# A change to a kernel

A Trainium2 kernel in raw Bass. Each change is traced through the code before it is run; then its result is given, and at the end why.

## The inputs

From the reference program:

~~~python
kernel_name = 'mk_seq_preln_d1_jaxref_r8_d16aee'
_drawn_inputs = setup_inputs
def setup_inputs(seed: int=0):
    np.random.seed(seed)
    _w = jnp.asarray
    def _L0_attn_setup():
        import jax, jax.numpy as jnp
        import numpy as np
        LN_EPS = 1e-05
        def _phi(x):
            return jax.nn.elu(x) + 1.0
        key = jax.random.key(seed)
        ks = jax.random.split(key, 5)
        B, N, D = (4, 1024, 128)
        s = 1.0 / np.sqrt(D)
        return {'H': jax.random.normal(ks[0], (B, N, D), dtype=jnp.float32), 'W_qkv': jax.random.normal(ks[1], (3 * D, D), dtype=jnp.float32) * s, 'b_qkv': jax.random.normal(ks[2], (3 * D,), dtype=jnp.float32) * 0.01, 'W_proj': jax.random.normal(ks[3], (D, D), dtype=jnp.float32) * s, 'b_proj': jax.random.normal(ks[4], (D,), dtype=jnp.float32) * 0.01, 'gamma': jnp.ones((D,), dtype=jnp.float32), 'beta': jnp.zeros((D,), dtype=jnp.float32)}
    _L0_attn_in = _L0_attn_setup()
    def _L0_ffn_setup():
        import jax, jax.numpy as jnp
        import numpy as np
        D_MODEL = 128
        HIDDEN = 512
        N_EXPERTS = 8
        TOP_K = 2
        key = jax.random.key(seed)
        k_x, k_r, k_w1, k_w2 = jax.random.split(key, 4)
        x = jax.random.normal(k_x, (2, 128, D_MODEL), dtype=jnp.float32)
        Wr = jax.random.normal(k_r, (D_MODEL, N_EXPERTS), dtype=jnp.float32) * 0.02
        W1 = jax.random.normal(k_w1, (N_EXPERTS, D_MODEL, HIDDEN), dtype=jnp.float32) * 0.02
        W2 = jax.random.normal(k_w2, (N_EXPERTS, HIDDEN, D_MODEL), dtype=jnp.float32) * 0.02
        return {'x': x, 'Wr': Wr, 'W1': W1, 'W2': W2}
    _L0_ffn_in = _L0_ffn_setup()
    _d = {'L0_attn_H': _L0_attn_in['H'], 'L0_attn_W_qkv': _L0_attn_in['W_qkv'], 'L0_attn_b_qkv': _L0_attn_in['b_qkv'], 'L0_attn_W_proj': _L0_attn_in['W_proj'], 'L0_attn_b_proj': _L0_attn_in['b_proj'], 'L0_attn_gamma': _L0_attn_in['gamma'], 'L0_attn_beta': _L0_attn_in['beta'], 'L0_ffn_Wr': _L0_ffn_in['Wr'], 'L0_ffn_W1': _L0_ffn_in['W1'], 'L0_ffn_W2': _L0_ffn_in['W2']}
    _x0 = _d['L0_attn_H']
    _d['L0_attn_H'] = jax.random.normal(jax.random.fold_in(jax.random.key(seed), 1), (16, 256, 128), dtype=_x0.dtype)
    del _x0
    return _d
def setup_inputs(seed=0):
    import zlib
    import numpy as np
    out = dict(_drawn_inputs(seed))
    spreads = {'L0_attn_gamma': (1.0, 0.2), 'L0_attn_beta': (0.0, 0.1)}
    factors = {'L0_ffn_Wr': 4.756, 'L0_ffn_W1': 4.547, 'L0_ffn_W2': 4.492}
    for name, (base, spread) in spreads.items():
        noise = np.random.default_rng([zlib.crc32(name.encode()), seed]).standard_normal(out[name].shape)
        drawn = base * np.exp(spread * noise) if base else spread * noise
        out[name] = jnp.asarray(drawn.astype(out[name].dtype))
    for name, factor in factors.items():
        out[name] = (out[name] * factor).astype(out[name].dtype)
    return out
~~~

## The kernel

This version passes the check below. Parts that the changes do not touch are left out, as marked.

~~~python
from contextlib import ExitStack
import concourse.bass as bass
from concourse import mybir
ALU = mybir.AluOpType
ACT = mybir.ActivationFunctionType
AX = mybir.AxisListType
F32 = mybir.dt.float32
F16 = mybir.dt.float16
BF16 = mybir.dt.bfloat16
I32 = mybir.dt.int32
P = 128
LN_EPS = 1e-5
DEN_MIN = 1e-6
NEG_HUGE = -3.0e38
# ... lines 15 to 18 left out
        self.least = unroll * (j if isinstance(j, int) else j_min) + c
    def slot(self, k):
        return self.c % k
# ... lines 22 to 25 left out
def build(nc, x, wqkv_t, b_all, wproj_t, gamma, beta, w_router, w1, w2, out):
    D = wproj_t.shape[0]
    TOK = x.shape[0] * x.shape[1] * x.shape[2] // D
    E = w_router.shape[1]
    HID = w1.shape[1] // E
    HEADS = 16
    HD = D // HEADS
    CH = HID // P
    TB = 2
    SEQ = TB * P
    NB = TOK // SEQ
    VW = D + HEADS
    UB = 4
    PT = 2 * TB
    REGION = TOK + P
    ROW = D + 4
# ... lines 42 to 45 left out
    assert D == P and NB % UB == 0 and HID % P == 0
    R = SEQ // HEADS
    assert R == HEADS == 16
    rows_dram = nc.dram_tensor("expert_rows", [E * REGION, ROW], F32, kind="Internal").ap()
    with ExitStack() as ctx:
        def sb(name, shape, dt=F32):
            return ctx.enter_context(nc.sbuf_tensor(name, shape, dt))
# ... lines 53 to 55 left out
            return ctx.enter_context(nc.semaphore(name))
        wqkv = sb("wqkv", [P, 3 * D])
        wproj = sb("wproj", [P, D])
        wproj_mean = sb("wproj_mean", [P, 1])
        wproj2 = sb("wproj2", [P, 2, D])
        wr = sb("wr", [P, E])
        wr_c = sb("wr_c", [P, E])
        w1_sb = sb("w1_sb", [P, E * HID])
# ... lines 64 to 69 stand in the diff
        bias_s = sb("bias_s", [P, 5 * D])
        bias3 = sb("bias3", [P, 5 * D], BF16)
        bias_h = sb("bias_h", [P, 5 * D], BF16)
        bias_m = sb("bias_m", [P, 5 * D], BF16)
        ones_b = sb("ones_b", [P, 4 * P], BF16)
        ones_h = sb("ones_h", [P, P], F16)
        before = sb("before", [P, P], F16)
        ident = sb("ident", [P, P])
# ... lines 78 to 80 left out
        first_key = sb("first_key", [P, PT, E])
# ... lines 82 to 87 left out
        pad_rows = sb("pad_rows", [P, ROW])
        x_sb = sb("x_sb", [P, NB, SEQ])
        stat1 = sb("stat1", [P, 2, TB, 6])
        moments = sb("moments", [P, 2, 3, TB, 2])
        nb1 = sb("nb1", [P, 2, TB])
        rp1 = sb("rp1", [P, 2, TB])
        xn = sb("xn", [P, 2, TB, D])
        xx = sb("xx", [P, 2, TB, D])
# ... lines 96 to 101 stand in the diff
        v_sb = sb("v_sb", [P, 2, TB, VW])
        kv_sb = sb("kv_sb", [P, 2, VW])
        den = sb("den", [P, 2, TB, HEADS])
        rden = sb("rden", [P, 2, TB, HEADS])
        attn = sb("attn", [P, 2, HD, 2 * HEADS])
        regrouped = sb("regrouped", [P, 2, TB, HD, R])
        attnT = sb("attnT", [P, 2, SEQ])
        x1T = sb("x1T", [P, 2, SEQ])
        squares = sb("squares", [P, 2, TB, D], BF16)
        rows = sb("rows", [P, UB, TB, ROW])
        stat3 = sb("stat3", [P, 2, TB, 6])
        logits = sb("logits", [P, PT, E])
        top1 = sb("top1", [P, PT])
        is_top = sb("is_top", [P, PT, E])
        key = sb("key", [P, PT, E])
        top_key = sb("top_key", [P, PT])
        chosen = sb("chosen", [P, PT, E], F16)
        rest = sb("rest", [P, PT, E])
        top2 = sb("top2", [P, PT])
        diff = sb("diff", [P, PT])
        gap = sb("gap", [P, PT])
        exp_gap = sb("exp_gap", [P, PT])
        gate_den = sb("gate_den", [P, PT])
        n_chosen = sb("n_chosen", [P, E])
        seen = sb("seen", [P, E], F16)
        pos_sel = sb("pos_sel", [P, PT, E])
        pos = sb("pos", [P, 2, PT], I32)
# ... lines 129 to 149 left out
        bank = [ps(f"bank{i}", [P, 512]) for i in range(8)]
        xnT_ps = bank[0][:, 0:SEQ]
        attnT_ps = bank[1][:, 0:SEQ]
        x1T_ps = bank[1][:, SEQ:2 * SEQ]
        sum_ps = bank[2][:, 0:VW]
        q_ps = bank[3][:, 0:SEQ]
        kv_ps = bank[4][:, :].rearrange("p (t c) -> p t c", t=TB)
        num_ps = bank[5][:, 0:TB * VW].rearrange("p (t c) -> p t c", t=TB)
        proj_ps = [bank[6 + h][:, :].rearrange("p (t k c) -> p t k c", t=TB, k=2) for h in range(2)]
        logit_ps = bank[2][:, 256:256 + PT * E].rearrange("p (t e) -> p t e", t=PT)
        rank_ps = bank[2][:, 320:320 + PT * E].rearrange("p (t e) -> p t e", t=PT)
        count_ps = bank[2][:, 384:384 + E]
        wr_mean_ps = bank[7][:, 0:E]
        got_ps = [bank[0 + h][:, 0:P] for h in range(2)]
# ... lines 164 to 170 stand in the diff
            "xn_done", "xx_done", "resid_done", "xnT_in_ps", "xnT_done", "q_in_ps", "kv_in_ps",
            "expk_done", "v_done", "expq_done", "phik_done", "phiq_done", "sum_in_ps",
            "kvsum_done", "num_in_ps", "den_done", "rden_done", "attn_done", "regrouped_done",
            "attnT_in_ps", "attnT_done", "proj_in_ps", "moments2_done", "x1_done", "x1T_in_ps",
            "x1T_done", "stats3_done", "row_tail_done",
            "logits_in_ps", "logits_read", "top1_done", "is_top_done", "key_done",
            "top_key_done", "chosen_done", "rest_done", "top2_done", "diff_done", "gap_done",
            "exp_gap_done", "gate_den_done", "n_chosen_done", "ranks_in_ps", "pos_sel_done",
            "seen_done", "pos_done", "counts_in_ps", "table_step", "table_done",
# ... lines 180 to 182 left out
        rows_free = [sem(f"rows_free{h}") for h in range(UB)]
        got_in = [sem(f"got_in{h}") for h in range(UT)]
        out_done = [sem(f"out_done{h}") for h in range(UT)]
        BUSY_AT_START, BUSY_AT_END, BUSY_BETWEEN = 12, 8, 11
        X_CHUNKS = [(0, 1), (1, 2), (2, 4), (4, NB)]
        def pass_1(eng, step):
            def peeled(s):
                def at(lag):
                    return Item(UB, (s - lag) // UB, (s - lag) % UB) if 0 <= s - lag < NB else None
                step(s, at)
            first = 2 * UB
            for s in range(first):
                peeled(s)
            with eng.Fori(first // UB, NB // UB) as j:
                for u in range(UB):
                    step(u, lambda lag: Item(UB, j, u - lag, first // UB))
# ... lines 199 to 224 left out
        def _(sp):
# ... lines 226 to 229 left out
            sp.dma_start(wqkv[:, :], wqkv_t).then_inc(S["weights_in"], 16)
            load_x(1)
            load_x(2)
            sp.dma_start(wproj[:, :], wproj_t).then_inc(S["weights_in"], 16)
            sp.dma_start(wr[:, :], w_router).then_inc(S["weights_in"], 16)
            load_x(3)
            sp.dma_start(w1_sb[:, :], w1).then_inc(S["ffn_in"], 16)
            sp.dma_start(w2_sb[:, :], w2).then_inc(S["ffn_in"], 16)
            sp.wait_ge(S["table_done"], 1)
            for h in range(UB):
                sp.wait_ge(rows_free[h], 16 * (1 + TB * (NB // UB)))
            def step(at):
                t = at(0)
                if t is not None:
                    row = sp.value_load(tile_row[0:1, bass.ds(t.n, 1)], min_val=0, max_val=E * REGION - P)
# ... lines 245 to 252 left out
        def _(pool):
# ... lines 254 to 256 left out
            g.iota(pad_rows[:, TOKEN:TOKEN + 1].bitcast(I32), pattern=[[1, 1]], base=TOK,
                   channel_multiplier=1).then_inc(S["pool_const"], 1)
            g.memset(neg_half[:, :], -0.5)
            g.memset(averaging[:, :], 1.0 / P)
            g.memset(ident[:, :], 0.0).then_inc(S["mask_step"], 1)
            pool.wait_ge(S["mask_step"], 2)
            g.affine_select(out=ident[:, :], in_=ident[:, :], compare_op=ALU.not_equal, fill=1.0,
                            base=0, pattern=[[-1, P]], channel_multiplier=1).then_inc(S["pool_const"], 1)
# ... lines 265 to 271 left out
            for m, pat in parts:
                g.affine_select(out=m, in_=m, compare_op=ALU.is_ge, fill=0.0, base=HD - 1,
                                pattern=[[-a, n] for a, n in pat], channel_multiplier=-1)\
                 .then_inc(S["pool_const"], 1)
            def more_constants():
# ... lines 277 to 295 left out
                g.iota(tile_end[:, :], pattern=[[P, NT]], base=P, channel_multiplier=0,
                       allow_small_or_imprecise_dtypes=True).then_inc(S["pool_const"], 1)
# ... lines 298 to 302 left out
            def scatter(b, last, tile):
                g.indirect_dma_start(
# ... lines 305 to 308 left out
                 .then_inc(rows_free[(b.c - (not last)) % UB], 16)
# ... lines 310 to 319 left out
            def step(u, at):
                b1, b2, b5, b6, b7, b8 = at(1), at(2), at(5), at(6), at(7), at(8)
# ... lines 322 to 324 left out
                if lo < hi:
                    pool.wait_ge(S["eps_added"], u_count(b1, b5, b6))
# ... lines 327 to 332 left out
                if b6 is not None:
                    if b6.least == 0:
                        pool.wait_ge(S["pool_const"], 5)
                    g.tensor_copy(rows[:, b6.slot(UB), :, TOKEN].bitcast(I32),
                                  token_no[:, bass.ds(TB * b6.n, TB)])
                    pool.wait_ge(S["rstd_done"], u_count(b1, b5, b6))
# ... lines 339 to 343 left out
                if b2 is not None:
                    h = b2.slot(2)
                    if b2.least == 0:
                        pool.wait_ge(S["affine_in"], 32)
                    pool.wait_ge(S["xx_done"], b2.n + 1)
# ... lines 349 to 363 left out
        def _(pe):
            t_ = nc.tensor
            def keep_busy(n, out):
                for _ in range(n):
                    t_.matmul(out, ones_b[:, 0:P], ones_b[:, :], start=True, stop=True)
            pe.wait_ge(S["ones_ready"], 1)
            keep_busy(BUSY_AT_START, bank[5][:, :])
            pe.wait_ge(S["pool_const"], 2)
            def step(u, at):
                b1, b2, b3, b4, b5, b6 = at(1), at(2), at(3), at(4), at(5), at(6)
                closes = b6 is not None and b6.c % 2 == 1
                n = pair(b6) if closes else None
                if b3 is not None:
                    h = b3.slot(2)
                    pe.wait_ge(S["phik_done"], b3.n + 1)
                    pe.wait_ge(S["v_done"], b3.n + 1)
                    if closes:
                        pe.wait_ge(S["logits_read"], n + 1)
                    for t in range(TB):
                        mm = t_.matmul(sum_ps, phi_k[:, h, t, :], v_sb[:, h, t, :],
                                       start=t == 0, stop=t == TB - 1)
                    mm.then_inc(S["sum_in_ps"], 1)
                if b2 is not None:
# ... lines 387 to 393 stand in the diff
                        mm = t_.matmul(kv_ps[:, t, :], xnT[:, h, P * t:P * t + P], wqkv[:, D:3 * D],
                                       start=False, stop=True)
                    mm.then_inc(S["kv_in_ps"], 1)
                if b4 is not None:
                    h = b4.slot(2)
                    pe.wait_ge(S["regrouped_done"], b4.n + 1)
                    for t in range(TB):
# ... lines 401 to 434 stand in the diff
                              start=True, stop=False)
                    for t in range(PT - 1):
                        t_.matmul(rank_ps[:, t + 1:PT, :], ones_h[:, :],
                                  chosen[:, t:t + 1, :].to_broadcast([P, PT - 1 - t, E]),
# ... lines 439 to 444 stand in the diff
                    if b4.least == 0:
                        pe.wait_ge(S["proj_const"], 2)
                        pe.wait_ge(S["router_const"], 1)
                    for t in range(TB):
                        t_.matmul(proj_ps[h][:, t, :, :], ones_b[:, 0:P], bias3[:, 3 * D:5 * D],
                                  start=True, stop=False)
                        mm = t_.matmul(proj_ps[h][:, t, :, :], attnT[:, h, P * t:P * t + P], wproj2[:, :, :],
                                       start=False, stop=True)
                    mm.then_inc(S["proj_in_ps"], 1)
                if b5 is not None:
                    h = b5.slot(2)
                    pe.wait_ge(S["x1T_done"], b5.n + 1)
                    if closes:
                        pe.wait_ge(S["pos_sel_done"], n + 1)
                    for t in range(TB):
                        mm = t_.matmul(logit_ps[:, TB * h + t, :], x1T[:, h, P * t:P * t + P], wr_c[:, :],
                                       start=True, stop=True)
                    mm.then_inc(S["logits_in_ps"], 1)
                if b1 is not None:
                    h = b1.slot(2)
                    pe.wait_ge(S["xn_done"], b1.n + 1)
                    for t in range(TB):
                        mm = t_.transpose(xnT_ps[:, P * t:P * t + P], xn[:, h, t, :], ident[:, :])
                    mm.then_inc(S["xnT_in_ps"], 1)
                    if b1.least == 0:
                        pe.wait_ge(S["weights_in"], 48)
                        t_.matmul(wr_mean_ps, averaging[:, :], wr[:, :], start=True, stop=True)\
                          .then_inc(S["router_mean_in_ps"], 1)
            pass_1(pe, step)
            pe.wait_ge(S["seen_done"], NB // 2)
            pe.wait_ge(S["pos_sel_done"], NB // 2)
            t_.matmul(count_ps, ones_h[:, :], seen[:, :], start=True, stop=True).then_inc(S["counts_in_ps"], 1)
            pe.wait_ge(S["ffn_in"], 32)
            pe.wait_ge(S["table_done"], 1)
            keep_busy(BUSY_BETWEEN, bank[7][:, :])
            def step(at):
                t3, t4, t5 = at(3), at(4), at(5)
                if t3 is not None:
                    h = t3.slot(2)
                    pe.wait_ge(S["got_n_done"], t3.n + 1)
                    t_.transpose(got_ps[h], got_n[:, h, :], ident[:, :]).then_inc(S["got_in_ps"], 1)
                if t4 is not None:
# ... lines 487 to 489 left out
                    for c in range(CH):
                        mm = t_.matmul(hid_ps[h][:, c, :], w1_tile[:, h, P * c:P * c + P], got_T[:, h, :],
                                       start=True, stop=True)
                    mm.then_inc(S["hid_in_ps"], 1)
                if t5 is not None:
# ... lines 495 to 497 left out
                    if t5.least >= 2:
                        pe.wait_ge(S["done_ready"], t5.n - 1)
                    for c in range(CH):
                        mm = t_.matmul(y_ps[h], hid[:, h, c, :], w2_sb[:, bass.ds(expert * HID + P * c, P)],
                                       start=c == 0, stop=c == CH - 1)
                    mm.then_inc(S["y_in_ps"], 1)
            pass_2(pe, step)
        @block.scalar
# ... lines 506 to 511 stand in the diff
                b1, b2, b4, b5, b6 = at(1), at(2), at(4), at(5), at(6)
                if b2 is not None:
                    h = b2.slot(2)
                    for t in range(TB):
# ... lines 516 to 533 stand in the diff
                if b1 is not None:
                    h = b1.slot(2)
                    act.wait_ge(S["nb1_done"], b1.n + 1)
                    for t in range(TB):
                        i = a.activation(xn[:, h, t, :], x_tile(b1, t), ACT.Identity,
                                         bias=nb1[:, h, t:t + 1], scale=moments[:, u % 2, 0, t, 1:2])
                    i.then_inc(S["xn_done"], 1)
                if b6 is not None and b6.c % 2 == 1:
                    act.wait_ge(S["gap_done"], pair(b6) + 1)
                    a.activation(exp_gap[:, :], gap[:, :], ACT.Exp).then_inc(S["exp_gap_done"], 1)
                if b4 is not None:
                    h = b4.slot(2)
                    act.wait_ge(S["proj_in_ps"], b4.n + 1)
                    for t in range(TB):
                        i = a.activation(squares[:, h, t, :], proj_ps[h][:, t, 0, :], ACT.Square, scale=D ** -0.5,
                                         accum_out=moments[:, (u + 1) % 2, 1, t, 1:2])
                    i.then_inc(S["moments2_done"], 1)
                if b1 is not None:
                    act.wait_ge(S["xnT_in_ps"], b1.n + 1)
                    a.copy(xnT[:, b1.slot(2), :], xnT_ps).then_inc(S["xnT_done"], 1)
            pass_1(act, step)
            def step(at):
# ... lines 556 to 560 left out
                if t3 is not None:
                    h = t3.slot(2)
                    act.wait_ge(S["got_in_ps"], t3.n + 1)
                    a.copy(got_T[:, h, :], got_ps[h]).then_inc(S["got_T_done"], 1)
            pass_2(act, step)
        @block.vector
        def _(dve):
            v = nc.vector
            v.memset(bias3[:, :], 0.0).then_inc(S["bias_step"], 1)
            v.memset(ones_b[:, :], 1.0).then_inc(S["ones_ready"], 1)
            v.memset(ones_h[:, :], 1.0)
            v.memset(v_sb[:, :, :, D:VW], 1.0)
            ROWS = slice(0, 65)
            def split_high(lo, hi, name, at_step):
                v.tensor_copy(bias_h[ROWS, lo:hi], bias_f[ROWS, lo:hi]).then_inc(S[name], 1)
                dve.wait_ge(S[name], at_step + 1)
                v.tensor_tensor(bias_r[ROWS, lo:hi], bias_f[ROWS, lo:hi], bias_h[ROWS, lo:hi], ALU.subtract)\
                 .then_inc(S[name], 1)
            def split_low(lo, hi, name, at_step, ready, by):
                dve.wait_ge(S[name], at_step + 2)
                v.tensor_copy(bias_m[64:65, lo:hi], bias_r[64:65, lo:hi]).then_inc(S[name], 1)
                v.tensor_copy(bias3[0:1, lo:hi], bias_h[0:1, lo:hi])
                dve.wait_ge(S[name], at_step + 3)
                v.tensor_tensor(bias_s[64:65, lo:hi], bias_r[64:65, lo:hi], bias_m[64:65, lo:hi], ALU.subtract)\
                 .then_inc(S[name], 1)
                v.tensor_copy(bias3[32:33, lo:hi], bias_r[32:33, lo:hi])
                dve.wait_ge(S[name], at_step + 4)
                v.tensor_copy(bias3[64:65, lo:hi], bias_s[64:65, lo:hi]).then_inc(S[ready], by)
# ... lines 589 to 599 stand in the diff
                v.tensor_reduce(wproj_mean[:, :], wproj[:, :], AX.X, ALU.add)
                v.tensor_reduce(bias_mean[ROWS, :], bias_f[ROWS, 3 * D:4 * D], AX.X, ALU.add).then_inc(S["proj_step"], 1)
                dve.wait_ge(S["router_mean_in_ps"], 1)
                v.tensor_tensor(wr_c[:, :], wr[:, :], wr_mean_ps, ALU.subtract).then_inc(S["router_const"], 1)
            def finish_projection():
                dve.wait_ge(S["proj_step"], 1)
                v.tensor_scalar_mul(wproj_mean[:, :], wproj_mean[:, :], 1.0 / D)
                v.tensor_scalar_mul(bias_mean[ROWS, :], bias_mean[ROWS, :], 1.0 / D).then_inc(S["proj_step"], 1)
                dve.wait_ge(S["proj_step"], 2)
                v.scalar_tensor_tensor(bias_f[ROWS, 4 * D:5 * D], bias_f[ROWS, 3 * D:4 * D],
                                       bias_mean[ROWS, 0:1], gamma_b[ROWS, :], ALU.subtract, ALU.mult)
                v.tensor_scalar(bias_f[ROWS, 3 * D:4 * D], bias_f[ROWS, 3 * D:4 * D],
                                bias_mean[ROWS, 0:1], None, ALU.subtract).then_inc(S["proj_step"], 1)
                v.tensor_scalar(wproj2[:, 0, :], wproj[:, :], wproj_mean[:, 0:1], None, ALU.subtract)
                v.scalar_tensor_tensor(wproj2[:, 1, :], wproj[:, :], wproj_mean[:, 0:1], gamma_b[:, :],
                                       ALU.subtract, ALU.mult).then_inc(S["proj_const"], 1)
            def split_projection_bias():
                dve.wait_ge(S["proj_step"], 3)
                split_high(3 * D, 5 * D, "proj_step", 3)
                split_low(3 * D, 5 * D, "proj_step", 3, "proj_const", 1)
            def stats(tag, b, out_stat, src):
                for t in range(TB):
                    i = v.bn_stats(out_stat[:, b.slot(2), t, :], src(t))
                i.then_inc(S[f"stats{tag}_done"], 1)
            def aggregate(tag, b, out_mv, stat):
                dve.wait_ge(S[f"stats{tag}_done"], b.n + 1)
                dve.sem_inc(S["passed_gate"], 1)
                for t in range(TB):
                    i = v.bn_aggr(out_mv(t), stat[:, b.slot(2), t, :])
                i.then_inc(S[f"moments{tag}_done"], 1)
            def per_expert(a):
                return a[:, :].unsqueeze(2).to_broadcast([P, PT, E])
            def coefficients(u, b1, b5, b6):
                h = b1.slot(2)
                dve.wait_ge(S["rstd_done"], u_count(b1, b5, b6))
                v.scalar_tensor_tensor(nb1[:, h, :], moments[:, u % 2, 0, :, 0], -1.0,
                                       moments[:, u % 2, 0, :, 1], ALU.mult, ALU.mult)
                v.tensor_scalar_add(rp1[:, h, :], moments[:, u % 2, 0, :, 1], 1.0).then_inc(S["nb1_done"], 1)
            def step(u, at):
                b0, b1, b2, b3, b4, b5, b6 = at(0), at(1), at(2), at(3), at(4), at(5), at(6)
                closes = b6 is not None and b6.c % 2 == 1
                n = pair(b6) if closes else None
                half = (b6.c // 2) % 2 if closes else None
                if closes:
                    dve.wait_ge(S["logits_in_ps"], b6.n + 1)
                    v.tensor_copy(logits[:, :, :], logit_ps).then_inc(S["logits_read"], 1)
                if closes:
                    dve.wait_ge(S["logits_read"], n + 1)
                    v.tensor_reduce(top1[:, :], logits[:, :, :], AX.X, ALU.max).then_inc(S["top1_done"], 1)
                lo, hi = span(b1, b5, b6)
                if lo < hi:
                    if b1 is not None:
                        dve.wait_ge(S["moments1_done"], b1.n + 1)
                    if b5 is not None:
                        dve.wait_ge(S["moments2_done"], b5.n + 1)
                    if b6 is not None:
                        dve.wait_ge(S["moments3_done"], b6.n + 1)
                    w = moments[:, u % 2, lo:hi, :, 1]
# ... lines 658 to 663 stand in the diff
                    v.tensor_tensor(attn[:, h, :, :].rearrange("p d (t g) -> p t g d", t=TB),
                                    num_ps[:, :, 0:D].rearrange("p t (g d) -> p t g d", g=HEADS),
# ... lines 666 to 685 stand in the diff
                        dve.wait_ge(S["pool_const"], 4)
                    dve.wait_ge(S["sum_in_ps"], b3.n + 1)
                    v.tensor_tensor(kv_sb[:, h, :], sum_ps, head_mask[:, :], ALU.mult)\
                     .then_inc(S["kvsum_done"], 1)
                if closes:
                    dve.wait_ge(S["key_done"], n + 1)
                    v.tensor_reduce(top_key[:, :], key[:, :, :], AX.X, ALU.max).then_inc(S["top_key_done"], 1)
                if b0 is not None:
                    if isinstance(b0.n, int):
                        for c, (first, _) in enumerate(X_CHUNKS):
                            if b0.n == first:
                                dve.wait_ge(x_in[c], 16)
                    stats(1, b0, stat1, lambda t: x_tile(b0, t))
                if b1 is not None and b5 is None:
                    coefficients(u, b1, b5, b6)
                    if b1.least == 0:
                        finish_biases()
                    if b1.least == 1:
                        prepare_projection()
                    if b1.least == 2:
                        split_projection_bias()
                if closes:
# ... lines 708 to 717 stand in the diff
                    dve.wait_ge(rows_free[b5.slot(UB)], 16 * (1 + TB * b5.round()))
                    for t in range(TB):
                        i = v.scalar_tensor_tensor(rows[:, b5.slot(UB), t, 0:D], proj_ps[b5.slot(2)][:, t, 1, :],
# ... lines 721 to 752 stand in the diff
                    v.tensor_tensor(gap[:, :].rearrange("p (b t) -> p b t", b=2),
                                    diff[:, :].rearrange("p (b t) -> p b t", b=2),
                                    rows[:, 2 * half:2 * half + 2, :, RSTD], ALU.mult).then_inc(S["gap_done"], 1)
                if b2 is not None:
                    h = b2.slot(2)
# ... lines 758 to 792 stand in the diff
                count[0] += 1
                ins.then_inc(S["table_step"], 1)
                dve.wait_ge(S["table_step"], count[0])
            v.memset(reached[:, :, 0:1], 1.0)
            dve.wait_ge(S["counts_in_ps"], 1)
            link(v.tensor_tensor(n_tok[:, :], count_ps, region_base[:, :], ALU.subtract))
            link(v.tensor_tensor(over[:, :, :], n_tok[:, :].unsqueeze(2).to_broadcast([P, E, TOK // P]),
                                 step_128[:, :, :], ALU.is_gt))
            link(v.tensor_reduce(n_tiles[:, :], over[:, :, :], AX.X, ALU.add))
            link(v.tensor_tensor(tiles_m[:, :, :], n_tiles[:, :].unsqueeze(1).to_broadcast([P, E, E]),
                                 upto[:, :, :], ALU.mult))
            link(v.tensor_reduce(tiles_upto[:, :], tiles_m[:, :, :], AX.X, ALU.add))
            v.tensor_tensor(reached[:, :, 1:E + 1], tile_no[:, :].unsqueeze(2).to_broadcast([P, NT, E]),
                            tiles_upto[:, :].unsqueeze(1).to_broadcast([P, NT, E]), ALU.is_ge)
            link(v.tensor_tensor(tiles_before[:, :], tiles_upto[:, :], n_tiles[:, :], ALU.subtract))
            v.tensor_tensor(mine[:, :, :], reached[:, :, 0:E], reached[:, :, 1:E + 1], ALU.subtract)
            link(v.scalar_tensor_tensor(row_base[:, :], tiles_before[:, :], float(P), count_ps, ALU.mult, ALU.add))
            link(v.tensor_tensor(row_of[:, :, :], row_base[:, :].unsqueeze(1).to_broadcast([P, NT, E]),
                                 tile_end[:, :].unsqueeze(2).to_broadcast([P, NT, E]), ALU.subtract))
            v.tensor_reduce(passed[:, :], reached[:, :, 1:E + 1], AX.X, ALU.add)
            link(v.tensor_tensor(row_sel[:, :, :], row_of[:, :, :], mine[:, :, :], ALU.mult))
            v.tensor_scalar_min(tile_expert[:, :], passed[:, :], float(E - 1))
            with nc.allow_low_precision("row numbers are whole and below 2^24"):
                v.tensor_reduce(tile_row[:, :], row_sel[:, :, :], AX.X, ALU.add).then_inc(S["table_done"], 1)
            dve.wait_ge(S["table_done"], 1)
            dve.wait_ge(S["ffn_in"], 32)
            def step(at):
# ... lines 820 to 827 left out
                if t2 is not None:
# ... lines 829 to 833 left out
                    v.tensor_scalar(got_n[:, h, :], got[:, s, 0:D], got[:, s, MEAN:MEAN + 1],
                                    got[:, s, RSTD:RSTD + 1], ALU.subtract, ALU.mult).then_inc(S["got_n_done"], 1)
                if t5 is not None:
# ... lines 837 to 842 left out
                    v.scalar_tensor_tensor(done[:, s, :], y_ps[h], got[:, s, GATE:GATE + 1], got[:, s, 0:D],
                                           ALU.mult, ALU.add).then_inc(S["done_ready"], 1)
            pass_2(dve, step)
def kernel(L0_attn_H, L0_attn_W_qkv, L0_attn_b_qkv, L0_attn_W_proj, L0_attn_b_proj, L0_attn_gamma,
# ... lines 847 to 851 left out
    B, N, D = H.shape
    W1, W2 = np.asarray(L0_ffn_W1), np.asarray(L0_ffn_W2)
    E, _, HID = W1.shape
    bias = np.concatenate([np.asarray(L0_attn_b_qkv), np.asarray(L0_attn_b_proj)])
# ... lines 856 to 876 left out
~~~

## The check

Each version is built for the chip and then run in the instruction-level simulator with its race detector on. The run must end, and the outputs must be finite and agree with the reference within bounds. A version can fail by a data race, a semaphore race, a deadlock, NaN or inf, wrong values, a read of memory that it has not written, or a refusal by the build. The simulator fills memory that was never written with NaN and refuses most reads of bytes that still belong to an earlier tile.

## Change 1, to the kernel above

~~~diff
--- before.py
+++ after.py
@@ -64,6 +64,7 @@
         w2_sb = sb("w2_sb", [P, E * HID])
         gamma_b = sb("gamma_b", [P, D])
         beta_b = sb("beta_b", [P, D])
+        bias_q = sb("bias_q", [P, 2])
         bias_f = sb("bias_f", [P, 5 * D])
         bias_mean = sb("bias_mean", [P, 1])
         bias_r = sb("bias_r", [P, 5 * D])
@@ -96,6 +97,7 @@
         resid = sb("resid", [P, UB, TB, D])
         xnT = sb("xnT", [P, 2, SEQ])
         exp_q = sb("exp_q", [P, 2, SEQ])
+        one_q = sb("one_q", [P, 2, SEQ])
         exp_k = sb("exp_k", [P, 2, TB, D])
         phi_q = sb("phi_q", [P, 2, SEQ])
         phi_k = sb("phi_k", [P, 2, TB, D])
@@ -164,7 +166,7 @@
         hid_ps = [bank[2 + h][:, :].rearrange("p (c t) -> p c t", c=CH) for h in range(2)]
         y_ps = [bank[4 + h][:, 0:D] for h in range(2)]
         S = {n: sem(n) for n in (
-            "weights_in", "bias_in", "affine_in", "ffn_in",
+            "weights_in", "bias_in", "bq_in", "bq_ready", "affine_in", "ffn_in",
             "pool_const", "ones_ready", "dve_const", "bias_step", "proj_step", "proj_const", "router_mean_in_ps",
             "router_const", "mask_step",
             "stats1_done", "moments1_done", "moments3_done", "eps_added", "rstd_done", "nb1_done",
@@ -387,7 +389,7 @@
                     h = b2.slot(2)
                     if b2.least == 0:
                         pe.wait_ge(S["weights_in"], 16)
-                        pe.wait_ge(S["dve_const"], 2)
+                        pe.wait_ge(S["dve_const"], 1)
                     pe.wait_ge(S["xnT_done"], b2.n + 1)
                     for t in range(TB):
                         t_.matmul(kv_ps[:, t, :], ones_b[:, 0:P], bias3[:, D:3 * D], start=True, stop=False)
@@ -401,34 +403,18 @@
                         mm = t_.transpose(attnT_ps[:, P * t:P * t + P],
                                           regrouped[:, h, t, :, :].rearrange("p d r -> p (d r)"), ident[:, :])
                     mm.then_inc(S["attnT_in_ps"], 1)
-                if b3 is not None:
-                    h = b3.slot(2)
-                    pe.wait_ge(S["kvsum_done"], b3.n + 1)
-                    pe.wait_ge(S["phiq_done"], b3.n + 1)
-                    for t in range(TB):
-                        mm = t_.matmul(num_ps[:, t, :], phi_q[:, h, P * t:P * t + P], kv_sb[:, h, :],
-                                       start=True, stop=True)
-                    mm.then_inc(S["num_in_ps"], 1)
                 if b2 is not None:
                     h = b2.slot(2)
                     if b2.least >= 1:
-                        pe.wait_ge(S["phiq_done"], b2.n)
-                    t_.matmul(q_ps, bias3[:, 0:D], ones_b[:, 0:SEQ], start=True, stop=False)
-                    t_.matmul(q_ps, wqkv[:, 0:D], xnT[:, h, :], start=False, stop=True)\
+                        pe.wait_ge(S["expq_done"], b2.n)
+                    t_.matmul(q_ps, wqkv[:, 0:D], xnT[:, h, :], start=True, stop=True)\
                       .then_inc(S["q_in_ps"], 1)
-                if b4 is None and b5 is not None:
-                    keep_busy(BUSY_AT_END, bank[5][:, :])
-                if b5 is not None:
-                    pe.wait_ge(S["x1_done"], b5.n + 1)
-                    if b4 is not None:
-                        pe.wait_ge(S["attnT_done"], b4.n + 1)
-                    for t in range(TB):
-                        mm = t_.transpose(x1T_ps[:, P * t:P * t + P], rows[:, b5.slot(UB), t, 0:D], ident[:, :])
-                    mm.then_inc(S["x1T_in_ps"], 1)
                 if closes:
                     if b6.least == 1:
                         pe.wait_ge(S["pool_const"], 5)
                     pe.wait_ge(S["chosen_done"], n + 1)
+                    if b3 is not None:
+                        pe.wait_ge(S["kvsum_done"], b3.n + 1)
                     if b6.least >= 2:
                         pe.wait_ge(S["seen_done"], n)
                     t_.matmul(rank_ps, ones_h[:, :], seen[:, :].unsqueeze(1).to_broadcast([P, PT, E]),
@@ -439,6 +425,23 @@
                                   start=False, stop=False)
                     t_.matmul(rank_ps, before[:, :], chosen[:, :, :], start=False, stop=True)\
                       .then_inc(S["ranks_in_ps"], 1)
+                if b3 is not None:
+                    h = b3.slot(2)
+                    pe.wait_ge(S["kvsum_done"], b3.n + 1)
+                    pe.wait_ge(S["phiq_done"], b3.n + 1)
+                    for t in range(TB):
+                        mm = t_.matmul(num_ps[:, t, :], phi_q[:, h, P * t:P * t + P], kv_sb[:, h, :],
+                                       start=True, stop=True)
+                    mm.then_inc(S["num_in_ps"], 1)
+                if b4 is None and b5 is not None:
+                    keep_busy(BUSY_AT_END, bank[5][:, :])
+                if b5 is not None:
+                    pe.wait_ge(S["x1_done"], b5.n + 1)
+                    if b4 is not None:
+                        pe.wait_ge(S["attnT_done"], b4.n + 1)
+                    for t in range(TB):
+                        mm = t_.transpose(x1T_ps[:, P * t:P * t + P], rows[:, b5.slot(UB), t, 0:D], ident[:, :])
+                    mm.then_inc(S["x1T_in_ps"], 1)
                 if b4 is not None:
                     h = b4.slot(2)
                     pe.wait_ge(S["attnT_done"], b4.n + 1)
@@ -506,6 +509,7 @@
         def _(act):
             a = nc.scalar
             act.dma_start(bias_f[0:65, 0:4 * D], b_all.partition_broadcast(65)).then_inc(S["bias_in"], 16)
+            act.dma_start(bias_q[:, 0:1], b_all[0:D].rearrange("(c a) -> c a", a=1)).then_inc(S["bq_in"], 16)
             act.dma_start(gamma_b[:, :], gamma.partition_broadcast(P)).then_inc(S["affine_in"], 16)
             act.dma_start(beta_b[:, :], beta.partition_broadcast(P)).then_inc(S["affine_in"], 16)
             def step(u, at):
@@ -516,18 +520,21 @@
                         i = a.activation(xx[:, h, t, :], x_tile(b2, t), ACT.Identity,
                                          bias=nb1[:, h, t:t + 1], scale=rp1[:, h, t:t + 1])
                     i.then_inc(S["xx_done"], 1)
+                if b4 is not None:
+                    act.wait_ge(S["attnT_in_ps"], b4.n + 1)
+                    a.copy(attnT[:, b4.slot(2), :], attnT_ps).then_inc(S["attnT_done"], 1)
                 if b2 is not None:
                     h = b2.slot(2)
                     act.wait_ge(S["kv_in_ps"], b2.n + 1)
                     a.copy(v_sb[:, h, :, 0:D], kv_ps[:, :, D:2 * D]).then_inc(S["v_done"], 1)
                     a.activation(exp_k[:, h, :, :], kv_ps[:, :, 0:D], ACT.Exp, bias=-1.0).then_inc(S["expk_done"], 1)
-                if b4 is not None:
-                    act.wait_ge(S["attnT_in_ps"], b4.n + 1)
-                    a.copy(attnT[:, b4.slot(2), :], attnT_ps).then_inc(S["attnT_done"], 1)
                 if b2 is not None:
                     h = b2.slot(2)
                     act.wait_ge(S["q_in_ps"], b2.n + 1)
-                    a.activation(exp_q[:, h, :], q_ps, ACT.Exp, bias=-1.0).then_inc(S["expq_done"], 1)
+                    if b2.least == 0:
+                        act.wait_ge(S["bq_ready"], 1)
+                    a.activation(one_q[:, h, :], q_ps, ACT.Identity, bias=bias_q[:, 1:2])
+                    a.activation(exp_q[:, h, :], q_ps, ACT.Exp, bias=bias_q[:, 0:1]).then_inc(S["expq_done"], 1)
                 if b5 is not None:
                     act.wait_ge(S["x1T_in_ps"], b5.n + 1)
                     a.copy(x1T[:, b5.slot(2), :], x1T_ps).then_inc(S["x1T_done"], 1)
@@ -589,11 +596,13 @@
             def prepare_biases():
                 dve.wait_ge(S["bias_in"], 16)
                 dve.wait_ge(S["bias_step"], 1)
-                v.tensor_scalar_add(bias_f[ROWS, 0:2 * D], bias_f[ROWS, 0:2 * D], 1.0).then_inc(S["bias_step"], 1)
+                v.tensor_scalar_add(bias_f[ROWS, D:2 * D], bias_f[ROWS, D:2 * D], 1.0).then_inc(S["bias_step"], 1)
                 dve.wait_ge(S["bias_step"], 2)
-                split_high(0, 3 * D, "bias_step", 2)
+                split_high(D, 3 * D, "bias_step", 2)
             def finish_biases():
-                split_low(0, 3 * D, "bias_step", 2, "dve_const", 2)
+                split_low(D, 3 * D, "bias_step", 2, "dve_const", 1)
+                dve.wait_ge(S["bq_in"], 16)
+                v.tensor_scalar_add(bias_q[:, 1:2], bias_q[:, 0:1], 1.0).then_inc(S["bq_ready"], 1)
             def prepare_projection():
                 dve.wait_ge(S["affine_in"], 32)
                 dve.wait_ge(S["weights_in"], 48)
@@ -658,6 +667,10 @@
                     v.tensor_scalar_add(w, w, LN_EPS).then_inc(S["eps_added"], 1)
                 if b1 is not None and b1.least == 0:
                     prepare_biases()
+                if closes:
+                    dve.wait_ge(S["top1_done"], n + 1)
+                    v.tensor_tensor(is_top[:, :, :], logits[:, :, :], per_expert(top1), ALU.is_equal)\
+                     .then_inc(S["is_top_done"], 1)
                 if b4 is not None:
                     h = b4.slot(2)
                     dve.wait_ge(S["rden_done"], b4.n + 1)
@@ -666,20 +679,16 @@
                                     rden[:, h, :, :].unsqueeze(3).to_broadcast([P, TB, HEADS, HD]),
                                     ALU.mult).then_inc(S["attn_done"], 1)
                 if closes:
-                    dve.wait_ge(S["top1_done"], n + 1)
-                    v.tensor_tensor(is_top[:, :, :], logits[:, :, :], per_expert(top1), ALU.is_equal)\
-                     .then_inc(S["is_top_done"], 1)
+                    if b6.least == 1:
+                        dve.wait_ge(S["pool_const"], 5)
+                    dve.wait_ge(S["is_top_done"], n + 1)
+                    v.tensor_tensor(key[:, :, :], is_top[:, :, :], first_key[:, :, :], ALU.mult)\
+                     .then_inc(S["key_done"], 1)
                 if b4 is not None:
                     h = b4.slot(2)
                     dve.wait_ge(S["attn_done"], b4.n + 1)
                     v.transpose(regrouped[:, h, :, :, :].rearrange("p a d r -> p d a r"),
                                 attn[:, h, :, :]).then_inc(S["regrouped_done"], 1)
-                if closes:
-                    if b6.least == 1:
-                        dve.wait_ge(S["pool_const"], 5)
-                    dve.wait_ge(S["is_top_done"], n + 1)
-                    v.tensor_tensor(key[:, :, :], is_top[:, :, :], first_key[:, :, :], ALU.mult)\
-                     .then_inc(S["key_done"], 1)
                 if b3 is not None:
                     h = b3.slot(2)
                     if b3.least == 0:
@@ -708,10 +717,6 @@
                     dve.wait_ge(S["top_key_done"], n + 1)
                     v.tensor_tensor(chosen[:, :, :], key[:, :, :], per_expert(top_key), ALU.is_equal)\
                      .then_inc(S["chosen_done"], 1)
-                if closes:
-                    dve.wait_ge(S["chosen_done"], n + 1)
-                    v.scalar_tensor_tensor(rest[:, :, :], chosen[:, :, :], NEG_HUGE, logits[:, :, :],
-                                           ALU.mult, ALU.add).then_inc(S["rest_done"], 1)
                 if b5 is not None:
                     dve.wait_ge(S["rstd_done"], u_count(b1, b5, b6))
                     dve.wait_ge(S["resid_done"], b5.n + 1)
@@ -721,32 +726,38 @@
                                                    moments[:, u % 2, 1, t, 1:2], resid[:, b5.slot(UB), t, :],
                                                    ALU.mult, ALU.add)
                     i.then_inc(S["x1_done"], 1)
+                if closes:
+                    v.tensor_reduce(n_chosen[:, :], chosen[:, :, :].rearrange("p t e -> p e t"), AX.X, ALU.add)\
+                     .then_inc(S["n_chosen_done"], 1)
+                if closes:
+                    dve.wait_ge(S["chosen_done"], n + 1)
+                    v.scalar_tensor_tensor(rest[:, :, :], chosen[:, :, :], NEG_HUGE, logits[:, :, :],
+                                           ALU.mult, ALU.add).then_inc(S["rest_done"], 1)
+                if closes:
+                    dve.wait_ge(S["ranks_in_ps"], n + 1)
+                    v.tensor_tensor(pos_sel[:, :, :], rank_ps, chosen[:, :, :], ALU.mult)\
+                     .then_inc(S["pos_sel_done"], 1)
+                if b1 is not None and b5 is not None:
+                    coefficients(u, b1, b5, b6)
+                if closes:
+                    dve.wait_ge(S["rest_done"], n + 1)
+                    v.tensor_reduce(top2[:, :], rest[:, :, :], AX.X, ALU.max).then_inc(S["top2_done"], 1)
+                if b5 is not None:
+                    dve.wait_ge(S["x1_done"], b5.n + 1)
+                    stats(3, b5, stat3, lambda t: rows[:, b5.slot(UB), t, 0:D])
+                if closes:
+                    dve.wait_ge(S["top2_done"], n + 1)
+                    v.tensor_tensor(diff[:, :], top2[:, :], top1[:, :], ALU.subtract).then_inc(S["diff_done"], 1)
                 if b3 is not None:
                     h = b3.slot(2)
                     dve.wait_ge(S["num_in_ps"], b3.n + 1)
                     v.tensor_scalar_max(den[:, h, :, :], num_ps[:, :, D:VW], DEN_MIN).then_inc(S["den_done"], 1)
                 if closes:
-                    dve.wait_ge(S["rest_done"], n + 1)
-                    v.tensor_reduce(top2[:, :], rest[:, :, :], AX.X, ALU.max).then_inc(S["top2_done"], 1)
-                if closes:
-                    v.tensor_reduce(n_chosen[:, :], chosen[:, :, :].rearrange("p t e -> p e t"), AX.X, ALU.add)\
-                     .then_inc(S["n_chosen_done"], 1)
-                if closes:
-                    dve.wait_ge(S["top2_done"], n + 1)
-                    v.tensor_tensor(diff[:, :], top2[:, :], top1[:, :], ALU.subtract).then_inc(S["diff_done"], 1)
-                if b0 is not None:
-                    if b0.least >= 2:
-                        dve.wait_ge(S["xn_done"], b0.n - 1)
-                    aggregate(1, b0, lambda t: moments[:, (u + 1) % 2, 0, t, :], stat1)
-                if b1 is not None and b5 is not None:
-                    coefficients(u, b1, b5, b6)
+                    dve.wait_ge(S["pos_sel_done"], n + 1)
+                    with nc.allow_low_precision("row numbers are whole and below 2^24"):
+                        v.tensor_reduce(pos[:, half, :], pos_sel[:, :, :], AX.X, ALU.add)
                 if b5 is not None:
-                    dve.wait_ge(S["x1_done"], b5.n + 1)
-                    stats(3, b5, stat3, lambda t: rows[:, b5.slot(UB), t, 0:D])
-                if closes:
-                    dve.wait_ge(S["ranks_in_ps"], n + 1)
-                    v.tensor_tensor(pos_sel[:, :, :], rank_ps, chosen[:, :, :], ALU.mult)\
-                     .then_inc(S["pos_sel_done"], 1)
+                    aggregate(3, b5, lambda t: moments[:, (u + 1) % 2, 2, t, :], stat3)
                 if closes:
                     dve.wait_ge(S["row_tail_done"], b6.n + 1)
                     dve.wait_ge(S["diff_done"], n + 1)
@@ -758,35 +769,33 @@
                     dve.wait_ge(S["expk_done"], b2.n + 1)
                     v.scalar_tensor_tensor(phi_k[:, h, :, :], exp_k[:, h, :, :], 1.0, kv_ps[:, :, 0:D],
                                            ALU.min, ALU.max).then_inc(S["phik_done"], 1)
-                if b3 is not None:
-                    h = b3.slot(2)
-                    dve.wait_ge(S["den_done"], b3.n + 1)
-                    v.reciprocal(rden[:, h, :, :], den[:, h, :, :]).then_inc(S["rden_done"], 1)
-                if closes:
-                    dve.wait_ge(S["n_chosen_done"], n + 1)
-                    v.tensor_tensor(seen[:, :], seen[:, :], n_chosen[:, :], ALU.add).then_inc(S["seen_done"], 1)
-                if closes:
-                    dve.wait_ge(S["pos_sel_done"], n + 1)
-                    with nc.allow_low_precision("row numbers are whole and below 2^24"):
-                        v.tensor_reduce(pos[:, half, :], pos_sel[:, :, :], AX.X, ALU.add)
-                if closes:
-                    dve.wait_ge(S["exp_gap_done"], n + 1)
-                    v.tensor_scalar_add(gate_den[:, :], exp_gap[:, :], 1.0).then_inc(S["gate_den_done"], 1)
                 if b2 is not None:
                     h = b2.slot(2)
                     dve.wait_ge(S["expq_done"], b2.n + 1)
                     v.scalar_tensor_tensor(phi_q[:, h, :].rearrange("p (c r) -> p r c", r=R),
                                            exp_q[:, h, :].rearrange("p (r c) -> p r c", r=R), 1.0,
-                                           q_ps.rearrange("p (r c) -> p r c", r=R), ALU.min, ALU.max)\
+                                           one_q[:, h, :].rearrange("p (r c) -> p r c", r=R), ALU.min, ALU.max)\
                      .then_inc(S["phiq_done"], 1)
                 if b2 is not None and b2.least == 0:
                     finish_projection()
+                if b3 is not None:
+                    h = b3.slot(2)
+                    dve.wait_ge(S["den_done"], b3.n + 1)
+                    v.reciprocal(rden[:, h, :, :], den[:, h, :, :]).then_inc(S["rden_done"], 1)
+                if closes:
+                    dve.wait_ge(S["exp_gap_done"], n + 1)
+                    v.tensor_scalar_add(gate_den[:, :], exp_gap[:, :], 1.0).then_inc(S["gate_den_done"], 1)
+                if b0 is not None:
+                    if b0.least >= 2:
+                        dve.wait_ge(S["xn_done"], b0.n - 1)
+                    aggregate(1, b0, lambda t: moments[:, (u + 1) % 2, 0, t, :], stat1)
                 if closes:
                     dve.wait_ge(S["gate_den_done"], n + 1)
                     v.reciprocal(rows[:, 2 * half:2 * half + 2, :, GATE],
                                  gate_den[:, :].rearrange("p (b t) -> p b t", b=2)).then_inc(S["pos_done"], 1)
-                if b5 is not None:
-                    aggregate(3, b5, lambda t: moments[:, (u + 1) % 2, 2, t, :], stat3)
+                if closes:
+                    dve.wait_ge(S["n_chosen_done"], n + 1)
+                    v.tensor_tensor(seen[:, :], seen[:, :], n_chosen[:, :], ALU.add).then_inc(S["seen_done"], 1)
             pass_1(dve, step)
             count = [0]
             def link(ins):
~~~

### Trace

1. Hunks in order.
- New SBUF `bias_q` [P,2] and `one_q` [P,2,SEQ]; new semaphores `bq_in`, `bq_ready`.
- PE: the `dve_const` wait drops from 2 to 1.
- PE: the q matmul (bank 3) loses its bias matmul and waits on `expq_done` instead of `phiq_done`. The num matmuls (bank 5) and x1T transposes (bank 1) move after the rank matmuls (bank 2), which gain a `kvsum_done` wait.
- ACT: a DMA into `bias_q[:, 0:1]`; the attnT copy moves before the v copy; a new Identity writes `one_q`; the Exp takes `bias_q[:, 0:1]`.
- DVE constants: the bias split covers D:3D, and `bias_q[:, 1:2]` is made.
- DVE step: is_top and key move before attn and regrouped; n_chosen, rest, pos_sel, coefficients, top2, stats3, diff, den, pos and aggregate 3 are reordered; phi_q reads `one_q`; rden, gate_den, aggregate 1 and seen move to the end.

2. Bias arithmetic. Formerly `q_ps` held q+b+1 and the Exp took bias -1.0. Now `q_ps` holds q, the Exp gives exp(q+b), and `one_q` is q+b+1. The min with 1.0 and the max give the same phi. Output partition c of `q_ps` is column c of `wqkv[:, 0:D]`, and `bias_q` row c is `b_all[c]`, so the orientation agrees. The printed matmuls read `bias3` only at D:3D and 3D:5D, so columns 0:D are not needed.

3. Who writes `bias_q` before ACT reads it? The DMA increments `bq_in` by 16. `finish_biases` waits for 16, writes column 1 and increments `bq_ready`; it runs in step 1 (`b1.least == 0`). ACT waits `bq_ready` at `b2.least == 0`, step 2. Both columns are ordered. ACT takes a [P,1] pointer bias and reads PSUM legally. `split_low(..., "dve_const", 1)` brings 1, and PE waits for 1.

4. `q_ps` reuse. ACT issues the `one_q` Identity, then the Exp with `expq_done`. ACT is strict FIFO, so the Exp's completion covers both reads. For item n PE waits `expq_done >= n`, and DVE no longer reads bank 3. That access is closed.

5. Can ACT overwrite `exp_q` or `one_q` slot n%2 while DVE still reads item n-2? The old `phiq_done` wait is gone. PE's sum matmul for b3 = n-1 waits `phik_done >= n`. DVE issues phi_k(n-1) a step after phi_q(n-2), and completes in order. The kv matmul follows, and ACT waits `kv_in_ps >= n+1` before writing. For n=5: `phik_done >= 5` covers phi_q(3). The chain holds.

6. `phi_q` slot reuse: in the step with b2=n, DVE waits `num_in_ps >= n` in the den block, which covers num(n-2). Safe.

7. Bank 2. The rank matmuls now follow the sum matmuls; DVE reads `sum_ps` for `kv_sb`, and `pe.wait_ge(S["kvsum_done"], b3.n + 1)` precedes the rank writes. Logits in a closing step wait `pos_sel_done`. The next sum matmul waits `phik_done` from a phi_k issued after pos_sel. In the tail with b3 None, `chosen_done` implies the earlier logits copy. No collision appears.

8. Banks 1 and 5. The x1T transposes wait `attnT_done`, and the next attnT transposes come after PE's `x1T_done` wait. The num matmul for b3 follows `regrouped_done` for b4, which is after attn's read of `num_ps`. `keep_busy` at s=NB+4 follows the previous step's `regrouped_done` wait.

9. Does the new order deadlock in a closing step? DVE reaches pos_sel after chosen, kvsum and x1. PE reaches rank after sum, kv, regrouped(b4), the previous step's `expq_done`, `chosen_done` and `kvsum_done`; DVE issues all of its own parts of these before pos_sel. PE then needs `phiq_done` (previous step), `x1_done` (already issued) and `attnT_done`. ACT's attnT copy now precedes its kv work and needs only `attnT_in_ps`. After pos_sel DVE waits `num_in_ps`, then `expk_done` and `expq_done`, which ACT gives before xn. No cycle is seen among the printed waits.

10. Moved aggregates. Aggregate 1 for b0=s writes `moments[(u+1)%2, 0]`; its last ACT reader is xn for item s-2, and `xn_done >= s-1` covers it. Aggregate 3 follows DVE's `rstd_done` wait in the b5 block. Its Pool lines are partly left out.

11. The moved n_chosen. The first closing step is s=7 (b6.c=1, n=0). DVE order is:
- `v.tensor_tensor(chosen[:, :, :], key..., per_expert(top_key), ALU.is_equal).then_inc(S["chosen_done"], 1)`
- b5 block: waits `rstd_done`, `resid_done`, `rows_free[...]`, then the x1 instructions
- `v.tensor_reduce(n_chosen[:, :], chosen[:, :, :].rearrange("p t e -> p e t"), AX.X, ALU.add)`
- only then `dve.wait_ge(S["chosen_done"], n + 1)` and rest.
Before the change, rest and its `chosen_done` wait stood ahead of n_chosen. That wait now follows it.

12. Does a wait in between cover chosen indirectly? `rstd_done` comes from Pool after `eps_added`, which DVE issues before is_top. `resid_done` is Pool's b5 work; its source block is left out, and no printed Pool line waits on `chosen_done`. `rows_free` is raised by scatter DMAs of earlier rows, released by an earlier `pos_done`. The printed wait on `chosen_done` outside DVE is PE's, and its result `ranks_in_ps` is awaited only at pos_sel, after n_chosen.

13. Is queue order enough? The Trainium skill's VectorE page says the DRAIN does not make a same-engine read-after-write safe, and that a semaphore is wanted. It also says one intervening DVE op removed the staleness in its measurement, so at s=7 the two x1 instructions may give right numbers on a chip, yet no semaphore orders the pair. At s=NB+5, b6=NB-1 closes and b5 is None, so n_chosen directly follows chosen with nothing between. Every other same-engine producer and consumer in this chain has a wait: key on `is_top_done`, top2 on `rest_done`, seen on `n_chosen_done`.

14. Remaining moves: top2 waits `rest_done`, diff waits `top2_done`, and pos waits `pos_sel_done`. Stats3 waits `x1_done`, rden waits `den_done`, and seen is written after `ranks_in_ps` was awaited. These stay ordered.

15. Weighing: the one fault found is the read of `chosen` by the n_chosen reduce ahead of any wait that covers its write. It occurs in every closing step on every schedule, first at s=7. The detector should report it as a data race before any output is compared. Wrong counts would be a later consequence.

Verdict before the run: it fails with a data race (chance of passing: 5 in 100).

### Result

The version failed with a data race.

~~~text
RaceCondition: Single-core race (core 0)
READ(chosen) without proper synchronization with prior op WRITE(chosen) which is DVE instruction #127, but this READ is only synchronized with DVE instructions through #124.
Prior Instruction I-3101 : DVE TensorTensor wait:S[top_key_done]>=1 out=[dt.float16@chosen_set:[[32, 128], [1, 32]]] in=[dt.float32@key_set:[[32, 128], [1, 32]], dt.float32@top_key_set:[[4, 128], [1, 4], [0, 8]]] op=AluOpType.is_equal  update:S[chosen_done]++1
Current Instruction I-3107 : DVE TensorReduce out=[dt.float32@n_chosen_set:[[8, 128], [1, 8]]] in=[dt.float16@chosen_set:[[32, 128], [1, 8], [8, 4]]] op=AluOpType.add axis=AxisListType.X  update:S[n_chosen_done]++1
~~~

## Trying a fix

Steps 11 to 13 found this fault: the message's I-3107 is the `n_chosen` reduce and I-3101 the `chosen` write, DVE #127, while the read is synchronized only through #124. The reduce needs `chosen_done >= n + 1` in front of it; its new position can stay.

~~~diff
--- before.py
+++ after.py
@@ -728,4 +728,5 @@
                     i.then_inc(S["x1_done"], 1)
                 if closes:
+                    dve.wait_ge(S["chosen_done"], n + 1)
                     v.tensor_reduce(n_chosen[:, :], chosen[:, :, :].rearrange("p t e -> p e t"), AX.X, ALU.add)\
                      .then_inc(S["n_chosen_done"], 1)
~~~

The wait asks for the increment that DVE's own earlier write of `chosen` raises, so it orders the reduce in loop and tail and cannot close a cycle. No semaphore count or tile changes. The later wait before `rest` is harmless. The remaining risk is a second fault behind this one, above all the earlier `aggregate(3, ...)`, whose Pool readers and the use of `passed_gate` are partly left out. The other printed orders hold, so a pass is likely. Chance of passing: 85 in 100.

The patched version passed the check.

The run confirms that the added wait orders the `chosen` read and that no other fault in this version stops the check; the patched version was not run on a chip. It cures the fault and keeps the earlier place of the `n_chosen` reduce. The second `chosen_done` wait, ahead of `rest`, is now redundant. No hunk was tested alone, and the printed code shows no other place to mend.

## Why change 1 failed

The deciding rule is on the Trainium skill's VectorE page: queue order and the DRAIN do not make a same-engine read-after-write safe. Before the change `rest`, with its `chosen_done` wait, stood ahead of the reduce and covered it. By that page one intervening DVE op removed the staleness, so at s=7 a chip may read right. At s=NB+5 the reduce follows the write directly; stale `chosen` and wrong `seen` are likely there (not run).

The trace in hindsight. Step 12 is false in one detail: at s=7 no earlier `pos_done` can have released a scatter, because the first `pos_done` is raised later in that same step. The first `rows_free` increment must come from left-out lines. Its line that `resid_done` is Pool's b5 work is not shown by the printed code either. Neither detail changes its conclusion. Steps 11 and 13 decided the case, and they hold. Step 12 ruled out cover through `rstd_done`, `resid_done` and `rows_free` partly on left-out Pool lines; the race report settles that for the simulator. Step 10's Pool lines and step 9's deadlock check are settled there by the pass of the patched version, which adds only one wait. The same pass bears out the new `bias_q`, `one_q` and bank orderings in the simulator.

To carry over. When DVE instructions are reordered, check for each moved reader that a wait which covers its producer's completion, directly or through a later increment ordered after it, still stands ahead of it, above all where it had relied on the wait of a neighbour such as `rest`. Check also the trips where conditional blocks between the pair are absent.
